# A change to a kernel

A Trainium2 kernel in Tile for eight cores. Each change is traced through the code before it is run; then its result is given, and at the end why.

## The inputs

From the reference program:

~~~python
kernel_name = 'mk_seq_preln_d2_jaxref_r8_2ea513'
~~~

The reference program's inputs, by name, type and shape, before any split over the cores:

~~~text
L0_attn_x: bfloat16 [2, 1024, 128]
L0_attn_Wg: bfloat16 [128, 128]
L0_attn_bg: bfloat16 [128]
L0_attn_Wv: bfloat16 [128, 128]
L0_attn_bv: bfloat16 [128]
L0_attn_Wd: bfloat16 [128, 128]
L0_attn_bd: bfloat16 [128]
L0_ffn_norm_scale: bfloat16 [128]
L0_ffn_w_router: bfloat16 [8, 128]
L0_ffn_w_up: bfloat16 [8, 512, 128]
L0_ffn_w_down: bfloat16 [8, 128, 256]
L1_attn_Wqkv: bfloat16 [1536, 128]
L1_attn_Wo: bfloat16 [128, 512]
L1_ffn_Wr: bfloat16 [128, 8]
L1_ffn_br: bfloat16 [8]
L1_ffn_W1: bfloat16 [8, 128, 512]
L1_ffn_b1: bfloat16 [8, 512]
L1_ffn_W2: bfloat16 [8, 512, 128]
L1_ffn_b2: bfloat16 [8, 128]
~~~

## The kernel

This version passes the check below.

~~~python
import numpy as np
import ml_dtypes
from contextlib import ExitStack
from concourse import mybir
import concourse.bass as bass
F32 = mybir.dt.float32
BF = mybir.dt.bfloat16
U32 = mybir.dt.uint32
ACT = mybir.ActivationFunctionType
ALU = mybir.AluOpType
AX = mybir.AxisListType
ENG = mybir.EngineType
G8 = [list(range(8))]
ALL = ("core_a", "core_b", "hbm")
def input_shard_spec():
    return {
        "L0_attn_x": ("core_a", ("core_b", "hbm"), None),
        "L0_ffn_w_up": (ALL, None, None),
        "L0_ffn_w_down": (ALL, None, None),
        "L1_attn_Wqkv": (ALL, None),
    }
def _const_bf():
    ident = np.eye(128)
    tri = np.triu(np.ones((128, 128)))
    T, D = 1024, 64
    pos = np.arange(T, dtype=np.float32)[:, None]
    div = np.exp(np.arange(0, D, 2, dtype=np.float32) * np.float32(-np.log(10000.0) / D))
    ang = pos * div
    pe = np.stack([np.sin(ang), np.cos(ang)], axis=-1).reshape(T, D)
    peT = np.concatenate([pe.T, pe.T], axis=0)
    a = np.concatenate([ident, 0.5 * ident, tri], axis=1).astype(ml_dtypes.bfloat16)
    return a, peT.astype(ml_dtypes.bfloat16)
def _core_table():
    t = np.zeros((8, 24), np.float32)
    for r in range(8):
        for s in range(8):
            m = 1.0 if (s // 4 == r // 4 and s > r) else 0.0
            t[r, s] = m
            t[r, 8 + s] = 1.0 - m
            t[r, 16 + s] = 1.0 if s // 4 == r // 4 else 0.0
    return t
def kernel(tc, ins, outs):
    with ExitStack() as es:
        es.enter_context(tc.manual_schedule(engines={ENG.PE, ENG.Activation, ENG.DVE}))
        _body(tc, ins, outs, es)
def _body(tc, ins, outs, es):
    nc = tc.nc
    P = es.enter_context(tc.sbuf_pool(name="sb", bufs=1))
    W2 = es.enter_context(tc.sbuf_pool(name="rot", bufs=3))
    cbf, pet = _const_bf()
    cbf_d = nc.inline_tensor(cbf, name="cbf")
    pet_d = nc.inline_tensor(pet, name="pet")
    ct_d = nc.inline_tensor(_core_table(), name="ctab")
    x = P.tile([128, 2, 128], BF, name="x")
    nc.sync.dma_start(out=x[:], in_=ins["L0_attn_x"].rearrange("b (p t) d -> p (b t) d", t=2))
    wup = P.tile([128, 2, 2, 128], BF, name="wup")
    nc.sync.dma_start(out=wup[:], in_=ins["L0_ffn_w_up"].rearrange("o (g p j) d -> p (o g) j d", g=2, p=128))
    cb = P.tile([128, 384], BF, name="cb")
    nc.sync.dma_start(out=cb[:], in_=cbf_d[:, :])
    wg3 = P.tile([128, 3, 128], BF, name="wg3")
    brow = P.tile([1, 4, 128], BF, name="brow")
    for i, k in enumerate(["L0_attn_bd", "L0_attn_bg", "L0_attn_bv"]):
        nc.gpsimd.dma_start(out=brow[:, i, :], in_=ins[k][:].unsqueeze(0))
    for i, k in enumerate(["L0_attn_Wd", "L0_attn_Wg", "L0_attn_Wv"]):
        nc.sync.dma_start(out=wg3[:, i, :], in_=ins[k][:, :])
    wdn = P.tile([128, 256], BF, name="wdn")
    nc.sync.dma_start(out=wdn[:], in_=ins["L0_ffn_w_down"].rearrange("o d f -> (o d) f"))
    pid = nc.gpsimd.partition_id()
    ct = P.tile([128, 24], F32, name="ct")
    nc.gpsimd.dma_start(out=ct[:], in_=ct_d[bass.ds(pid, 1), :].to_broadcast([128, 24]))
    nc.sync.dma_start(out=brow[:, 3, :], in_=ins["L0_ffn_norm_scale"][:].unsqueeze(0))
    wr0 = P.tile([8, 128], BF, name="wr0")
    nc.sync.dma_start(out=wr0[:], in_=ins["L0_ffn_w_router"][:, :])
    wqkv = P.tile([96, 2, 128], BF, name="wqkv")
    nc.sync.dma_start(out=wqkv[:], in_=ins["L1_attn_Wqkv"].rearrange("(p j) d -> p j d", j=2))
    wo = P.tile([128, 512], BF, name="wo")
    nc.sync.dma_start(out=wo[:], in_=ins["L1_attn_Wo"][:, :])
    wr1 = P.tile([128, 8], BF, name="wr1")
    nc.sync.dma_start(out=wr1[:], in_=ins["L1_ffn_Wr"][:, :])
    br1 = P.tile([1, 8], BF, name="br1")
    nc.sync.dma_start(out=br1[:], in_=ins["L1_ffn_br"][:].unsqueeze(0))
    b1r = P.tile([8, 512], BF, name="b1r")
    nc.sync.dma_start(out=b1r[:], in_=ins["L1_ffn_b1"][:, :])
    b2r = P.tile([1, 8, 128], BF, name="b2r")
    nc.sync.dma_start(out=b2r[:], in_=ins["L1_ffn_b2"][:, :].unsqueeze(0))
    pe = P.tile([128, 1024], BF, name="pe")
    w1 = P.tile([128, 8, 512], BF, name="w1")
    w2 = P.tile([128, 8, 4, 128], BF, name="w2")
    ident = cb[:, 0:128]
    hident = cb[:, 128:256]
    tri = cb[:, 256:384]
    eps5 = P.tile([128, 1], F32, name="eps5")
    nc.vector.memset(eps5[:], 1e-5)
    eps11 = P.tile([128, 1], F32, name="eps11")
    nc.vector.memset(eps11[:], 1e-11)
    ones = P.tile([128, 1], BF, name="ones")
    nc.vector.memset(ones[:], 1.0)
    orow = P.tile([1, 128], BF, name="orow")
    nc.vector.memset(orow[:], 1.0)
    hrow = P.tile([1, 1], BF, name="hrow")
    nc.vector.memset(hrow[:], 0.5)
    qrt = P.tile([1, 1], BF, name="qrt")
    nc.vector.memset(qrt[:], 0.25)
    zeros = P.tile([128, 256], BF, name="zeros")
    nc.vector.memset(zeros[:], 0.0)
    wz = P.tile([128, 512], BF, name="wz")
    nc.vector.memset(wz[:], 0.0)
    iot = P.tile([128, 8], F32, name="iot")
    for e in range(8):
        nc.vector.memset(iot[:, e : e + 1], float(e))
    Q = P.tile([128, 1024], BF, name="Q")
    KZ = [P.tile([128, 1024], BF, name="KZ%d" % b) for b in range(2)]
    V = P.tile([128, 16, 65], BF, name="V")
    junk = P.tile([128, 4], F32, name="junk")
    def preload(fn, after):
        nc.scalar.activation(junk[:, 0:1], after, fn, scale=0.0)
    def stats(src, tag):
        st = P.tile([128, 2, 6], F32, name="st" + tag)
        mv = P.tile([128, 2, 2], F32, name="mv" + tag)
        for t in range(2):
            nc.vector.bn_stats(st[:, t, :], src[:, t, :])
        for t in range(2):
            nc.vector.bn_aggr(mv[:, t, :], st[:, t, :])
        return mv
    def root(mv, tag, eps, scale=1.0):
        sd = P.tile([128, 2], F32, name="sd" + tag)
        nc.scalar.activation(sd[:], mv[:, :, 1], ACT.Sqrt, bias=eps[:], scale=scale)
        return sd
    def inv(sd, tag):
        rs = P.tile([128, 2], F32, name="rs" + tag)
        nc.vector.reciprocal(rs[:], sd[:])
        return rs
    def normalize(dst, src, mv, rs, eng=None):
        for t in range(2):
            (eng or nc.vector).tensor_scalar(dst[:, t, :], src[:, t, :], mv[:, t, 0:1], rs[:, t : t + 1], ALU.subtract, ALU.mult)
    def flip2(ps, src):
        for t in range(2):
            nc.tensor.transpose(ps[:, t, :], src[:, t, :], ident)
    with tc.psum_pool(name="psA", bufs=1) as pa:
        pwm = pa.tile([128, 256], F32, name="pwm")
        def warm(n, cols=256, to=None):
            for _ in range(n):
                nc.tensor.matmul((pwm if to is None else to)[:, 0:cols], lhsT=wz[:, 0:128], rhs=wz[:, 0:cols], start=True, stop=True)
        preload(ACT.Sqrt, eps5[:])
        mvA = stats(x, "A")
        sdA = root(mvA, "A", eps5)
        preload(ACT.Silu, sdA[:, 0:1])
        rsA = inv(sdA, "A")
        xa = P.tile([128, 2, 128], BF, name="xa")
        normalize(xa, x, mvA, rsA)
        pw = pa.tile([128, 4, 128], BF, name="pw", tag="pw")
        for g in range(2):
            for j in range(2):
                nc.tensor.transpose(pw[:, g * 2 + j, :], wup[:, g, j, :], ident)
        wmu = P.tile([128, 512], BF, name="wmu")
        nc.scalar.copy(wmu[:], pw[:].rearrange("p a b -> p (a b)"))
        wall = P.tile([128, 8, 512], BF, name="wall")
        with tc.collective(replica_groups=G8, shared_outs=[wall[:]], sems=1) as cc:
            n = cc.remote_dma_broadcast_einops(wall[:], wmu[:], remote_sem=cc.sems[0], repeat="R p f -> S p R f")
            cc.wait_inc(cc.sems[0], n, acquire=[wall[:]])
        ptA = pa.tile([128, 2, 128], BF, name="ptA", tag="pt")
        flip2(ptA, xa)
        xaT = P.tile([128, 256], BF, name="xaT")
        nc.vector.tensor_copy(xaT[:].rearrange("d (p t) -> d t p", t=2), ptA[:])
        pb = pa.tile([128, 4], F32, name="pb", tag="pb")
        for i, r in enumerate((hrow, hrow, orow)):
            nc.tensor.matmul(pb[:, i : i + 1], lhsT=brow[:, i, :], rhs=r[:, 0:1], start=True, stop=True)
        bcol = P.tile([128, 3], F32, name="bcol")
        nc.vector.tensor_copy(bcol[:], pb[:, 0:3])
        gts = []
        pg3 = []
        for i in range(3):
            pg = pa.tile([128, 256], F32, name="pg%d" % i)
            nc.tensor.matmul(pg[:], lhsT=wg3[:, i, :], rhs=xaT[:], start=True, stop=True)
            pg3.append(pg)
        for i, sc in enumerate((0.5, 0.5, 1.0)):
            tg = P.tile([128, 256], F32 if i == 0 else BF, name="tg%d" % i)
            nc.scalar.activation(tg[:], pg3[i][:], ACT.Tanh, bias=bcol[:, i : i + 1], scale=sc)
            gts.append(tg)
        td, tg, tv = gts
        preload(ACT.Sqrt, tv[:, 0:1])
        pwd = pa.tile([128, 2, 128], BF, name="pwd", tag="pt")
        for j in range(2):
            nc.tensor.transpose(pwd[:, j, :], wdn[:].rearrange("d (p j) -> d j p", j=2)[:, j, :], ident)
        wmd = P.tile([128, 256], BF, name="wmd")
        nc.vector.tensor_copy(wmd[:], pwd[:].rearrange("p a b -> p (a b)"))
        a = P.tile([128, 256], F32, name="a")
        nc.vector.tensor_scalar(a[:], td[:], 0.499, 0.5, ALU.mult, ALU.add)
        Pp = P.tile([128, 256], BF, name="Pp")
        nc.vector.tensor_tensor_scan(Pp[:], a[:], zeros[:], 1.0, ALU.mult, ALU.add)
        xs = P.tile([128, 256], BF, name="xs")
        nc.vector.scalar_tensor_tensor(xs[:], tg[:], 1.0, tv[:], ALU.add, ALU.mult)
        ssrc = P.tile([128, 8, 2], F32, name="ssrc")
        nc.vector.scalar_tensor_tensor(ssrc[:, :, 0], ct[:, 0:8], Pp[:, 255:256], ct[:, 8:16], ALU.mult, ALU.add)
        hl = P.tile([128, 256], BF, name="hl")
        nc.vector.tensor_tensor_scan(hl[:], a[:], xs[:], 0.0, ALU.mult, ALU.add)
        nc.vector.tensor_scalar(ssrc[:, :, 1], ct[:, 0:8], hl[:, 255:256], None, ALU.mult)
        srcv = P.tile([128, 8, 2], F32, name="srcv")
        with tc.collective(replica_groups=G8, shared_outs=[srcv[:]], sems=1) as cc:
            n = cc.remote_dma_broadcast_einops(srcv[:], ssrc[:], remote_sem=cc.sems[0], rearrange="R p S c -> S p R c")
            cc.wait_inc(cc.sems[0], n, acquire=[srcv[:]])
        wdall = P.tile([128, 8, 256], BF, name="wdall")
        with tc.collective(replica_groups=G8, shared_outs=[wdall[:]], sems=1) as cc:
            n = cc.remote_dma_broadcast_einops(wdall[:], wmd[:], remote_sem=cc.sems[0], repeat="R p f -> S p R f")
            cc.wait_inc(cc.sems[0], n, acquire=[wdall[:]])
        po = pa.tile([64, 8, 128], BF, name="po", tag="pw")
        for h in range(8):
            nc.tensor.transpose(po[:, h, :], wo[:, h * 64 : h * 64 + 64], ident)
        pq = pa.tile([128, 2, 96], BF, name="pq", tag="pt")
        for j in range(2):
            nc.tensor.transpose(pq[:, j, :], wqkv[:, j, :], ident[0:96, 0:96])
        woT = P.tile([64, 8, 128], BF, name="woT")
        nc.vector.tensor_copy(woT[:], po[:])
        px = pa.tile([128, 2, 128], F32, name="px", tag="pg0")
        hlv = hl[:].rearrange("e (p t) -> e t p", t=2)
        ppv = Pp[:].rearrange("e (p t) -> e t p", t=2)
        for t in range(2):
            nc.tensor.matmul(px[:, t, :], lhsT=hlv[:, t, :], rhs=hident, start=(t == 0), stop=False)
        hin = P.tile([128, 8], F32, name="hin")
        hini = nc.vector.tensor_tensor_scan(hin[:], srcv[:, :, 0], srcv[:, :, 1], 0.0, ALU.mult, ALU.add)
        for wdst, wsrc in (
            (pe[:], pet_d[:, :]),
            (w1[:], ins["L1_ffn_W1"].rearrange("e d f -> d e f")),
            (w2[:], ins["L1_ffn_W2"].rearrange("e (p j) d -> p e j d", j=4)),
        ):
            dma = nc.sync.dma_start(out=wdst, in_=wsrc)
            tc.add_manual_dep(dma.ins, hini.ins.name, mybir.DependencyInfo(mybir.DependencyClass.Sync, mybir.DependencyReason.DATA), reason="bulk load after the scan exchange")
        dg = P.tile([128, 128], BF, name="dg")
        nc.vector.tensor_scalar(dg[:], hident, hin[:, 7:8], None, ALU.mult)
        for t in range(2):
            nc.tensor.matmul(px[:, t, :], lhsT=ppv[:, t, :], rhs=dg[:], start=False, stop=(t == 1))
        x1 = P.tile([128, 2, 128], F32, name="x1")
        nc.vector.tensor_tensor(x1[:], px[:], x[:], ALU.add)
        pm = pa.tile([128, 48], BF, name="pm", tag="pb")
        nc.tensor.transpose(pm[:, 0:8], wr0[:], ident[0:8, 0:8])
        for j in range(4):
            nc.tensor.transpose(pm[:, 8 + 8 * j : 16 + 8 * j], b1r[:].rearrange("e (p j) -> e j p", j=4)[:, j, :], ident[0:8, 0:8])
        pns = pa.tile([128, 1], F32, name="pns", tag="pg1")
        nc.tensor.matmul(pns[:], lhsT=brow[:, 3, :], rhs=orow[:, 0:1], start=True, stop=True)
        warm(12)
        mvB = stats(x1, "B")
        sdX = root(mvB, "X", eps11, scale=1.0 + 1e-6)
        sdB = root(mvB, "B", eps5)
        preload(ACT.Silu, sdB[:, 0:1])
        wqkT = P.tile([128, 192], BF, name="wqkT")
        nc.vector.tensor_copy(wqkT[:].rearrange("d (p j) -> d j p", j=2), pq[:])
        rsX = inv(sdX, "X")
        xn = P.tile([128, 2, 128], BF, name="xn")
        normalize(xn, x1, mvB, rsX)
        ptB = pa.tile([128, 2, 128], BF, name="ptB", tag="pt")
        flip2(ptB, xn)
        rsB = inv(sdB, "B")
        nscol = P.tile([128, 1], F32, name="nscol")
        nc.vector.tensor_copy(nscol[:], pns[:])
        wrT = P.tile([128, 8], BF, name="wrT")
        nc.vector.tensor_copy(wrT[:], pm[:, 0:8])
        xnT = P.tile([128, 2, 128], BF, name="xnT")
        nc.vector.tensor_scalar(xnT[:], ptB[:], nscol[:], None, ALU.mult)
        psr = pa.tile([128, 2, 8], F32, name="psr", tag="pg1")
        for t in range(2):
            nc.tensor.matmul(psr[:, t, :], lhsT=xnT[:, t, :], rhs=wrT[:], start=True, stop=True)
        mx = P.tile([128, 2, 8], F32, name="mx")
        ix = P.tile([128, 2, 8], U32, name="ix")
        rsc = P.tile([128, 2, 8], F32, name="rsc")
        nc.vector.tensor_copy(rsc[:], psr[:])
        for t in range(2):
            nc.vector.max(mx[:, t, :], rsc[:, t, :])
        dl = P.tile([128, 2], F32, name="dl")
        nc.vector.tensor_tensor(dl[:], mx[:, :, 0], mx[:, :, 1], ALU.subtract)
        for t in range(2):
            nc.vector.max_index(ix[:, t, :], mx[:, t, :], rsc[:, t, :])
        b1T = P.tile([128, 4, 8], F32, name="b1T")
        nc.vector.tensor_copy(b1T[:].rearrange("p j e -> p (j e)"), pm[:, 8:40])
        wr1f = P.tile([128, 8], F32, name="wr1f")
        nc.vector.tensor_scalar(wr1f[:], wr1[:], 1.0 / 1024.0, None, ALU.mult)
        tdl = P.tile([128, 2], F32, name="tdl")
        ixf = P.tile([128, 2, 8], F32, name="ixf")
        wt = P.tile([128, 2, 2], F32, name="wt")
        oh = P.tile([128, 2, 2, 8], F32, name="oh")
        we = P.tile([128, 2, 8], F32, name="we")
        nc.vector.tensor_copy(ixf[:], ix[:])
        for k in range(2):
            nc.vector.tensor_tensor(oh[:, k], iot[:].unsqueeze(1).to_broadcast([128, 2, 8]), ixf[:, :, k : k + 1].to_broadcast([128, 2, 8]), ALU.is_equal)
        def router_tail():
            nc.scalar.activation(tdl[:], dl[:], ACT.Tanh, scale=0.5)
            nc.gpsimd.tensor_scalar(wt[:, 0, :], tdl[:], 0.5, 0.5, ALU.mult, ALU.add)
            nc.gpsimd.tensor_scalar(wt[:, 1, :], tdl[:], -0.5, 0.5, ALU.mult, ALU.add)
            for k in range(2):
                nc.gpsimd.tensor_tensor(oh[:, k], oh[:, k], wt[:, k, :].unsqueeze(2).to_broadcast([128, 2, 8]), ALU.mult)
            nc.gpsimd.tensor_tensor(we[:], oh[:, 0], oh[:, 1], ALU.add)
    base = P.tile([128, 2, 128], F32, name="base")
    with tc.psum_pool(name="psB", bufs=1, reuse_waits="tile") as pb_:
        pacc = pb_.tile([128, 2, 128], F32, name="pacc")
        xnTf = xnT[:].rearrange("d t p -> d (t p)")
        def up(e):
            pg = pb_.tile([128, 2, 256], F32, name="pgt", tag="pgt", bufs=3)
            pu = pb_.tile([128, 2, 256], F32, name="pu", tag="pu", bufs=2)
            for j in range(2):
                nc.tensor.matmul(pg[:, j, :], lhsT=wall[:, e, (2 + j) * 128 : (3 + j) * 128], rhs=xnTf, start=True, stop=True)
            for j in range(2):
                nc.tensor.matmul(pu[:, j, :], lhsT=wall[:, e, j * 128 : (j + 1) * 128], rhs=xnTf, start=True, stop=True)
            sg = W2.tile([128, 2, 256], BF, name="sg", bufs=4)
            nc.scalar.activation(sg[:], pg[:], ACT.Silu)
            return pu, sg
        def glu(pu, sg):
            h = W2.tile([128, 2, 256], BF, name="h", bufs=4)
            nc.vector.tensor_tensor(h[:], pu[:], sg[:], ALU.mult)
            return h
        def down(e, h):
            py = pb_.tile([128, 2, 128], F32, name="py", tag="py", bufs=2)
            for t in range(2):
                for j in range(2):
                    nc.tensor.matmul(py[:, t, :], lhsT=h[:, j, t * 128 : (t + 1) * 128], rhs=wdall[:, e, j * 128 : (j + 1) * 128], start=(j == 0), stop=(j == 1))
            return py
        def scale(e, py):
            y = W2.tile([128, 2, 128], BF, name="y", bufs=4)
            for t in range(2):
                if t == 1 and e in (1, 2, 4, 5, 7):
                    nc.vector.tensor_scalar(y[:, t, :], py[:, t, :], we[:, t, e : e + 1], None, ALU.mult)
                else:
                    nc.scalar.activation(y[:, t, :], py[:, t, :], ACT.Copy, scale=we[:, t, e : e + 1])
            return y
        def acc(e, y):
            nc.tensor.matmul(pacc[:].rearrange("p t d -> p (t d)"), lhsT=ident, rhs=y[:].rearrange("p t d -> p (t d)"), start=(e == 0), stop=(e == 7))
        us, hs, pys, ys = {}, {}, {}, {}
        for s in range(11):
            if s < 8:
                us[s] = up(s)
            if s == 0:
                router_tail()
                normalize(base, x1, mvB, rsB, eng=nc.gpsimd)
                nc.gpsimd.tensor_tensor(base[:], base[:], x1[:], ALU.add)
            if 1 <= s < 9:
                hs[s - 1] = glu(*us[s - 1])
                pys[s - 1] = down(s - 1, hs[s - 1])
            if 2 <= s < 10:
                ys[s - 2] = scale(s - 2, pys[s - 2])
            if s >= 3:
                acc(s - 3, ys[s - 3])
        x2 = P.tile([128, 2, 128], F32, name="x2")
        nc.vector.tensor_tensor(x2[:], pacc[:], base[:], ALU.add)
    preload(ACT.Sqrt, ys[7][:, 0, 0:1])
    nc.gpsimd.memset(KZ[0][64:128, :], 0.0)
    nc.gpsimd.memset(KZ[1][0:64, :], 0.0)
    nc.gpsimd.memset(V[:, :, 64:65], 1.0)
    xall = P.tile([128, 8, 256], BF, name="xall")
    xcT = P.tile([128, 256], BF, name="xcT")
    mvC = stats(x2, "C")
    sdC = root(mvC, "C", eps5)
    preload(ACT.Exp, sdC[:, 0:1])
    rsC = inv(sdC, "C")
    xc = P.tile([128, 2, 128], BF, name="xc")
    normalize(xc, x2, mvC, rsC)
    attT = P.tile([64, 2, 1024], BF, name="attT")
    arx = P.tile([64, 8, 256], BF, name="arx")
    with tc.psum_pool(name="psC", bufs=2, reuse_waits="tile") as pc:
        pwc = pc.tile([128, 512], F32, name="pwc", tag="po")
        ptC = pc.tile([128, 2, 128], BF, name="ptC", tag="pt2")
        warm(10, to=pwc)
        flip2(ptC, xc)
        nc.vector.tensor_copy(xcT[:].rearrange("d (p t) -> d t p", t=2), ptC[:])
        with tc.collective(replica_groups=G8, shared_outs=[xall[:]], sems=1) as cc:
            n = cc.remote_dma_broadcast_einops(xall[:], xcT[:], remote_sem=cc.sems[0], repeat="R p f -> S p R f")
            cc.wait_inc(cc.sems[0], n, acquire=[xall[:]])
        warm(12, to=pwc)
        xf = xall[:].rearrange("d r c -> d (r c)")
        def proj(pk, w0, c):
            nc.tensor.matmul(pk, lhsT=ident, rhs=pe[:, c * 512 : c * 512 + 512], start=True, stop=False)
            for b in range(2):
                nc.tensor.matmul(pk[b * 64 : b * 64 + 64, :], lhsT=wqkT[:, w0 : w0 + 64], rhs=xf[:, b * 1024 + c * 512 : b * 1024 + c * 512 + 512], start=False, stop=True)
        def vproj(b):
            pv = pc.tile([128, 8, 64], F32, name="pv", tag="po")
            for i in range(8):
                nc.tensor.matmul(pv[:, i, :], lhsT=xf[:, b * 1024 + i * 128 : b * 1024 + (i + 1) * 128], rhs=wqkT[:, 128:192], start=True, stop=True)
            nc.vector.tensor_copy(V[:, b * 8 : b * 8 + 8, 0:64], pv[:])
        kk = pc.tile([128, 1024], F32, name="kk", tag="ps")
        qq = pc.tile([128, 1024], F32, name="qq", tag="ps")
        q0 = pc.tile([128, 512], F32, name="q0", tag="pt2")
        proj(kk[:, 0:512], 64, 0)
        proj(qq[:, 0:512], 0, 1)
        proj(kk[:, 512:1024], 64, 1)
        proj(q0[:], 0, 0)
        nc.scalar.copy(KZ[0][0:64, 0:512], kk[0:64, 0:512])
        nc.vector.tensor_copy(Q[:, 512:1024], qq[:, 0:512])
        nc.scalar.copy(KZ[0][0:64, 512:1024], kk[0:64, 512:1024])
        nc.vector.tensor_copy(KZ[1][64:128, 0:512], kk[64:128, 0:512])
        nc.vector.tensor_copy(KZ[1][64:128, 512:1024], kk[64:128, 512:1024])
        vproj(0)
        vproj(1)
        units = [(qt, b) for qt in range(7, -1, -1) for b in range(2)]
        sps = {}
        pts = {}
        pos = {}
        def scores(u):
            qt, b = units[u]
            ps = pc.tile([128, 1024], F32, name="ps", tag="ps")
            for kt in range(qt + 1):
                nc.tensor.matmul(ps[:, kt * 128 : kt * 128 + 128], lhsT=KZ[b][:, kt * 128 : kt * 128 + 128], rhs=Q[:, qt * 128 : qt * 128 + 128], start=True, stop=True)
            sps[u] = ps
        def expo(u):
            qt, b = units[u]
            ps = sps.pop(u)
            W = (qt + 1) * 128
            pt_ = W2.tile([128, 1024], BF, name="PT", bufs=4)
            nc.scalar.activation(pt_[:, 0:W], ps[:, 0:W], ACT.Exp, scale=0.125)
            nc.vector.tensor_tensor(pt_[:, W - 128 : W], pt_[:, W - 128 : W], tri, ALU.mult)
            pts[u] = pt_
        def attend(u):
            qt, b = units[u]
            pt_ = pts.pop(u)
            if b == 0:
                pos[qt] = pc.tile([128, 2, 65], F32, name="po", tag="po")
            o = pos[qt]
            for kt in range(qt + 1):
                nc.tensor.matmul(o[:, b, :], lhsT=pt_[:, kt * 128 : kt * 128 + 128], rhs=V[:, b * 8 + kt, :], start=(kt == 0), stop=(kt == qt))
        def fin(qt):
            o = pos.pop(qt)
            rden = W2.tile([128, 2], F32, name="rden")
            nc.vector.reciprocal(rden[:], o[:, :, 64])
            att = W2.tile([128, 2, 64], BF, name="att")
            nc.vector.tensor_tensor(att[:], o[:, :, 0:64], rden[:].unsqueeze(2).to_broadcast([128, 2, 64]), ALU.mult)
            return att
        def flip(qt, att):
            pt2 = pc.tile([64, 2, 128], BF, name="pt2", tag="pt2")
            for b in range(2):
                nc.tensor.transpose(pt2[:, b, :], att[:, b, :], ident)
            nc.vector.tensor_copy(attT[:, :, qt * 128 : qt * 128 + 128], pt2[:])
        scores(0)
        scores(1)
        atts = {}
        for u in range(16):
            expo(u)
            if u == 0:
                nc.vector.tensor_copy(Q[:, 0:512], q0[:])
            if u + 2 < 16:
                scores(u + 2)
            if u >= 1:
                attend(u - 1)
            if u >= 2 and u % 2 == 0:
                atts[units[u - 1][0]] = fin(units[u - 1][0])
            if u >= 3 and u % 2 == 1:
                flip(units[u - 2][0], atts[units[u - 2][0]])
        attend(15)
        preload(ACT.Sqrt, rsC[:, 0:1])
        flip(0, fin(0))
        with tc.collective(replica_groups=G8, shared_outs=[arx[:]], sems=1) as cc:
            n = cc.remote_dma_broadcast_einops(arx[:], attT[:].rearrange("f b (s c) -> f (b s) c", s=4), remote_sem=cc.sems[0], rearrange="R f S c -> S f R c")
            cc.wait_inc(cc.sems[0], n, acquire=[arx[:]])
    with tc.psum_pool(name="psD", bufs=1, reuse_waits="tile") as pd:
        pwd_ = pd.tile([128, 256], F32, name="pwd_")
        pp_ = pd.tile([128, 2, 128], F32, name="pp_")
        warm(9, to=pwd_)
        arv = arx[:].rearrange("f r (p t) -> f r t p", t=2)
        for t in range(2):
            for h in range(8):
                nc.tensor.matmul(pp_[:, t, :], lhsT=arv[:, h, t, :], rhs=woT[:, h, :], start=(h == 0), stop=(h == 7))
        warm(10, to=pwd_)
        x3 = P.tile([128, 2, 128], F32, name="x3")
        nc.vector.tensor_tensor(x3[:], pp_[:], x2[:], ALU.add)
        mvD = stats(x3, "D")
        sdD = root(mvD, "D", eps5)
        rsD = inv(sdD, "D")
        xh = P.tile([128, 2, 128], BF, name="xh")
        normalize(xh, x3, mvD, rsD)
        pxs = pd.tile([128, 1], F32, name="pxs")
        for t in range(2):
            nc.tensor.matmul(pxs[:], lhsT=xh[:, t, :], rhs=ones[:], start=(t == 0), stop=(t == 1))
        xsum = P.tile([128, 1], F32, name="xsum")
        nc.vector.tensor_copy(xsum[:], pxs[:])
        psc = pd.tile([1, 8], F32, name="psc")
        nc.tensor.matmul(psc[:], lhsT=qrt[:], rhs=br1[:], start=True, stop=False)
        ptD = pd.tile([128, 2, 128], BF, name="ptD")
        flip2(ptD, xh)
        nc.tensor.matmul(psc[:], lhsT=xsum[:], rhs=wr1f[:], start=False, stop=True)
        scs = P.tile([1, 8, 8], F32, name="scs")
        nc.vector.tensor_tensor(scs[:], psc[:].unsqueeze(1).to_broadcast([1, 8, 8]), ct[0:1, 16:24].unsqueeze(2).to_broadcast([1, 8, 8]), ALU.mult)
        scr = P.tile([1, 8, 8], F32, name="scr")
        with tc.collective(replica_groups=G8, shared_outs=[scr[:]], sems=1) as cc:
            n = cc.remote_dma_broadcast_einops(scr[:], scs[:], remote_sem=cc.sems[0], rearrange="R p S e -> S p R e")
            cc.wait_inc(cc.sems[0], n, acquire=[scr[:]])
        warm(10, to=pwd_)
        xhT = P.tile([128, 2, 128], BF, name="xhT")
        nc.vector.tensor_copy(xhT[:], ptD[:])
        sc = P.tile([1, 8], F32, name="sc")
        nc.vector.reduce_sum(sc[:], scr[:].rearrange("p r e -> p e r"), axis=AX.X)
        mx1 = P.tile([1, 8], F32, name="mx1")
        ix1 = P.tile([1, 8], U32, name="ix1")
        nc.vector.max(mx1[:], sc[:])
        nc.vector.max_index(ix1[:], mx1[:], sc[:])
        rp = nc.tensor.value_load(ix1[0:1, 0:1], min_val=0, max_val=7)
        ra = nc.scalar.value_load(ix1[0:1, 0:1], min_val=0, max_val=7)
        rv = nc.vector.value_load(ix1[0:1, 0:1], min_val=0, max_val=7)
        hT = P.tile([128, 4, 256], BF, name="hT")
        xhf = xhT[:].rearrange("d t p -> d (t p)")
        pf = pd.tile([128, 2, 128], F32, name="pf")
        for j in range(4):
            ph = pd.tile([128, 256], F32, name="ph", tag="ph", bufs=2)
            nc.tensor.matmul(ph[:], lhsT=w1[:, bass.ds(rp, 1), :].rearrange("d o (p j) -> d (o j) p", j=4)[:, j, :], rhs=xhf, start=True, stop=True)
            if j % 2 == 0:
                nc.scalar.activation(hT[:, j, :], ph[:], ACT.Relu, bias=b1T[:, j, bass.ds(ra, 1)])
            else:
                nc.vector.tensor_scalar(hT[:, j, :], ph[:], b1T[:, j, bass.ds(rv, 1)], 0.0, ALU.add, ALU.max)
        for t in range(2):
            nc.tensor.matmul(pf[:, t, :], lhsT=orow[:], rhs=b2r[:, bass.ds(rp, 1), :].rearrange("p o d -> p (o d)"), start=(t == 0), stop=False)
        for j in range(4):
            for t in range(2):
                nc.tensor.matmul(pf[:, t, :], lhsT=hT[:, j, t * 128 : (t + 1) * 128], rhs=w2[:, bass.ds(rp, 1), j, :].rearrange("p o d -> p (o d)"), start=False, stop=(j == 3 and t == 1))
        ob = P.tile([128, 256], BF, name="ob")
        nc.vector.tensor_tensor(ob[:].rearrange("p (t d) -> p t d", t=2), pf[:], x3[:], ALU.add)
        oall = P.tile([128, 8, 256], BF, name="oall")
        with tc.collective(replica_groups=G8, shared_outs=[oall[:]], sems=1) as cc:
            n = cc.remote_dma_broadcast_einops(oall[:], ob[:], remote_sem=cc.sems[0], repeat="R p f -> S p R f")
            cc.wait_inc(cc.sems[0], n, acquire=[oall[:]])
        nc.sync.dma_start(
            out=outs[0].rearrange("b (r p t) d -> p (b r) t d", p=128, t=2),
            in_=oall[:].rearrange("p r (t d) -> p r t d", t=2),
        )
~~~

## The check

Each version is built for the chip and then run in the instruction-level simulator with its race detector on. The run must end, and the outputs must be finite and agree with the reference within bounds. A version can fail by a data race, a semaphore race, a deadlock, NaN or inf, wrong values, a read of memory that it has not written, or a refusal by the build. The simulator fills memory that was never written with NaN and refuses most reads of bytes that still belong to an earlier tile. Tile gives a tile its slot at its first write; tiles of one tag take their slots in the order in which the code first writes them, while other ready work may be reordered; a deadlock over slots is found when the kernel is built.

## Change 1, to the kernel above

~~~diff
--- before.py
+++ after.py
@@ -29,7 +29,8 @@
     pe = np.stack([np.sin(ang), np.cos(ang)], axis=-1).reshape(T, D)
     peT = np.concatenate([pe.T, pe.T], axis=0)
     a = np.concatenate([ident, 0.5 * ident, tri], axis=1).astype(ml_dtypes.bfloat16)
-    return a, peT.astype(ml_dtypes.bfloat16)
+    sel = np.repeat(np.eye(8), 128, axis=1).astype(ml_dtypes.bfloat16)
+    return a, sel, peT.astype(ml_dtypes.bfloat16)
 def _core_table():
     t = np.zeros((8, 24), np.float32)
     for r in range(8):
@@ -47,8 +48,9 @@
     nc = tc.nc
     P = es.enter_context(tc.sbuf_pool(name="sb", bufs=1))
     W2 = es.enter_context(tc.sbuf_pool(name="rot", bufs=3))
-    cbf, pet = _const_bf()
+    cbf, sel_c, pet = _const_bf()
     cbf_d = nc.inline_tensor(cbf, name="cbf")
+    sel_d = nc.inline_tensor(sel_c, name="selc")
     pet_d = nc.inline_tensor(pet, name="pet")
     ct_d = nc.inline_tensor(_core_table(), name="ctab")
     x = P.tile([128, 2, 128], BF, name="x")
@@ -83,6 +85,8 @@
     nc.sync.dma_start(out=b1r[:], in_=ins["L1_ffn_b1"][:, :])
     b2r = P.tile([1, 8, 128], BF, name="b2r")
     nc.sync.dma_start(out=b2r[:], in_=ins["L1_ffn_b2"][:, :].unsqueeze(0))
+    sel = P.tile([8, 8, 128], BF, name="sel")
+    nc.sync.dma_start(out=sel[:].rearrange("k e d -> k (e d)"), in_=sel_d[:, :])
     pe = P.tile([128, 1024], BF, name="pe")
     w1 = P.tile([128, 8, 512], BF, name="w1")
     w2 = P.tile([128, 8, 4, 128], BF, name="w2")
@@ -109,7 +113,7 @@
     for e in range(8):
         nc.vector.memset(iot[:, e : e + 1], float(e))
     Q = P.tile([128, 1024], BF, name="Q")
-    KZ = [P.tile([128, 1024], BF, name="KZ%d" % b) for b in range(2)]
+    K = P.tile([128, 1024], BF, name="K")
     V = P.tile([128, 16, 65], BF, name="V")
     junk = P.tile([128, 4], F32, name="junk")
     def preload(fn, after):
@@ -155,9 +159,11 @@
         wmu = P.tile([128, 512], BF, name="wmu")
         nc.scalar.copy(wmu[:], pw[:].rearrange("p a b -> p (a b)"))
         wall = P.tile([128, 8, 512], BF, name="wall")
-        with tc.collective(replica_groups=G8, shared_outs=[wall[:]], sems=1) as cc:
-            n = cc.remote_dma_broadcast_einops(wall[:], wmu[:], remote_sem=cc.sems[0], repeat="R p f -> S p R f")
-            cc.wait_inc(cc.sems[0], n, acquire=[wall[:]])
+        wdall = P.tile([128, 8, 256], BF, name="wdall")
+        srcv = P.tile([128, 8, 2], F32, name="srcv")
+        cca = tc.collective(replica_groups=G8, shared_outs=[wall[:], srcv[:], wdall[:]], sems=3)
+        cc = cca.__enter__()
+        nw = cc.remote_dma_broadcast_einops(wall[:], wmu[:], remote_sem=cc.sems[0], repeat="R p f -> S p R f")
         ptA = pa.tile([128, 2, 128], BF, name="ptA", tag="pt")
         flip2(ptA, xa)
         xaT = P.tile([128, 256], BF, name="xaT")
@@ -179,11 +185,6 @@
             gts.append(tg)
         td, tg, tv = gts
         preload(ACT.Sqrt, tv[:, 0:1])
-        pwd = pa.tile([128, 2, 128], BF, name="pwd", tag="pt")
-        for j in range(2):
-            nc.tensor.transpose(pwd[:, j, :], wdn[:].rearrange("d (p j) -> d j p", j=2)[:, j, :], ident)
-        wmd = P.tile([128, 256], BF, name="wmd")
-        nc.vector.tensor_copy(wmd[:], pwd[:].rearrange("p a b -> p (a b)"))
         a = P.tile([128, 256], F32, name="a")
         nc.vector.tensor_scalar(a[:], td[:], 0.499, 0.5, ALU.mult, ALU.add)
         Pp = P.tile([128, 256], BF, name="Pp")
@@ -195,14 +196,17 @@
         hl = P.tile([128, 256], BF, name="hl")
         nc.vector.tensor_tensor_scan(hl[:], a[:], xs[:], 0.0, ALU.mult, ALU.add)
         nc.vector.tensor_scalar(ssrc[:, :, 1], ct[:, 0:8], hl[:, 255:256], None, ALU.mult)
-        srcv = P.tile([128, 8, 2], F32, name="srcv")
-        with tc.collective(replica_groups=G8, shared_outs=[srcv[:]], sems=1) as cc:
-            n = cc.remote_dma_broadcast_einops(srcv[:], ssrc[:], remote_sem=cc.sems[0], rearrange="R p S c -> S p R c")
-            cc.wait_inc(cc.sems[0], n, acquire=[srcv[:]])
-        wdall = P.tile([128, 8, 256], BF, name="wdall")
-        with tc.collective(replica_groups=G8, shared_outs=[wdall[:]], sems=1) as cc:
-            n = cc.remote_dma_broadcast_einops(wdall[:], wmd[:], remote_sem=cc.sems[0], repeat="R p f -> S p R f")
-            cc.wait_inc(cc.sems[0], n, acquire=[wdall[:]])
+        ns = cc.remote_dma_broadcast_einops(srcv[:], ssrc[:], remote_sem=cc.sems[1], rearrange="R p S c -> S p R c")
+        pwd = pa.tile([128, 2, 128], BF, name="pwd", tag="pt")
+        for j in range(2):
+            nc.tensor.transpose(pwd[:, j, :], wdn[:].rearrange("d (p j) -> d j p", j=2)[:, j, :], ident)
+        wmd = P.tile([128, 256], BF, name="wmd")
+        nc.scalar.copy(wmd[:], pwd[:].rearrange("p a b -> p (a b)"))
+        nd = cc.remote_dma_broadcast_einops(wdall[:], wmd[:], remote_sem=cc.sems[2], repeat="R p f -> S p R f")
+        cc.wait_inc(cc.sems[1], ns, acquire=[srcv[:]])
+        cc.wait_inc(cc.sems[0], nw, acquire=[wall[:]])
+        cc.wait_inc(cc.sems[2], nd, acquire=[wdall[:]])
+        cca.__exit__(None, None, None)
         po = pa.tile([64, 8, 128], BF, name="po", tag="pw")
         for h in range(8):
             nc.tensor.transpose(po[:, h, :], wo[:, h * 64 : h * 64 + 64], ident)
@@ -269,79 +273,94 @@
         nc.vector.tensor_tensor(dl[:], mx[:, :, 0], mx[:, :, 1], ALU.subtract)
         for t in range(2):
             nc.vector.max_index(ix[:, t, :], mx[:, t, :], rsc[:, t, :])
+        tdl = P.tile([128, 2], F32, name="tdl")
+        ixf = P.tile([128, 2, 8], F32, name="ixf")
+        oh = P.tile([128, 2, 2, 8], BF, name="oh")
+        osum = P.tile([128, 2, 8], BF, name="osum")
+        odif = P.tile([128, 2, 8], BF, name="odif")
+        we = P.tile([128, 2, 8], BF, name="we")
+        nc.vector.tensor_copy(ixf[:], ix[:])
+        for t in range(2):
+            for k in range(2):
+                nc.vector.tensor_scalar(oh[:, k, t, :], iot[:], ixf[:, t, k : k + 1], 0.5, ALU.is_equal, ALU.mult)
+        nc.vector.tensor_tensor(osum[:], oh[:, 0], oh[:, 1], ALU.add)
+        nc.vector.tensor_tensor(odif[:], oh[:, 0], oh[:, 1], ALU.subtract)
         b1T = P.tile([128, 4, 8], F32, name="b1T")
         nc.vector.tensor_copy(b1T[:].rearrange("p j e -> p (j e)"), pm[:, 8:40])
-        wr1f = P.tile([128, 8], F32, name="wr1f")
-        nc.vector.tensor_scalar(wr1f[:], wr1[:], 1.0 / 1024.0, None, ALU.mult)
-        tdl = P.tile([128, 2], F32, name="tdl")
-        ixf = P.tile([128, 2, 8], F32, name="ixf")
-        wt = P.tile([128, 2, 2], F32, name="wt")
-        oh = P.tile([128, 2, 2, 8], F32, name="oh")
-        we = P.tile([128, 2, 8], F32, name="we")
-        nc.vector.tensor_copy(ixf[:], ix[:])
-        for k in range(2):
-            nc.vector.tensor_tensor(oh[:, k], iot[:].unsqueeze(1).to_broadcast([128, 2, 8]), ixf[:, :, k : k + 1].to_broadcast([128, 2, 8]), ALU.is_equal)
-        def router_tail():
-            nc.scalar.activation(tdl[:], dl[:], ACT.Tanh, scale=0.5)
-            nc.gpsimd.tensor_scalar(wt[:, 0, :], tdl[:], 0.5, 0.5, ALU.mult, ALU.add)
-            nc.gpsimd.tensor_scalar(wt[:, 1, :], tdl[:], -0.5, 0.5, ALU.mult, ALU.add)
-            for k in range(2):
-                nc.gpsimd.tensor_tensor(oh[:, k], oh[:, k], wt[:, k, :].unsqueeze(2).to_broadcast([128, 2, 8]), ALU.mult)
-            nc.gpsimd.tensor_tensor(we[:], oh[:, 0], oh[:, 1], ALU.add)
     base = P.tile([128, 2, 128], F32, name="base")
+    xe = P.tile([128, 8, 256], BF, name="xe")
+    wbs = P.tile([128, 8, 256], BF, name="wbs")
+    wr1f = P.tile([128, 8], F32, name="wr1f")
     with tc.psum_pool(name="psB", bufs=1, reuse_waits="tile") as pb_:
         pacc = pb_.tile([128, 2, 128], F32, name="pacc")
         xnTf = xnT[:].rearrange("d t p -> d (t p)")
-        def up(e):
-            pg = pb_.tile([128, 2, 256], F32, name="pgt", tag="pgt", bufs=3)
-            pu = pb_.tile([128, 2, 256], F32, name="pu", tag="pu", bufs=2)
+        normalize(base, x1, mvB, rsB, eng=nc.gpsimd)
+        nc.gpsimd.tensor_tensor(base[:], base[:], x1[:], ALU.add)
+        def gate(e):
+            pg = pb_.tile([128, 2, 256], F32, name="pgt", tag="pgt", bufs=2)
             for j in range(2):
                 nc.tensor.matmul(pg[:, j, :], lhsT=wall[:, e, (2 + j) * 128 : (3 + j) * 128], rhs=xnTf, start=True, stop=True)
+            sg = W2.tile([128, 2, 256], BF, name="sg", bufs=6)
+            nc.scalar.activation(sg[:], pg[:], ACT.Silu)
+            return sg
+        def wbc(q):
+            pw2 = pb_.tile([128, 2, 256], F32, name="pwb", tag="pwb", bufs=2)
+            for i in range(2):
+                nc.tensor.matmul(pw2[:, i, :], lhsT=sel[:, 2 * q + i, :], rhs=weT[:], start=True, stop=True)
+            return pw2
+        def up(e):
+            pu = pb_.tile([128, 2, 256], F32, name="pu", tag="pu", bufs=3)
             for j in range(2):
-                nc.tensor.matmul(pu[:, j, :], lhsT=wall[:, e, j * 128 : (j + 1) * 128], rhs=xnTf, start=True, stop=True)
-            sg = W2.tile([128, 2, 256], BF, name="sg", bufs=4)
-            nc.scalar.activation(sg[:], pg[:], ACT.Silu)
-            return pu, sg
+                nc.tensor.matmul(pu[:, j, :], lhsT=wall[:, e, j * 128 : (j + 1) * 128], rhs=xe[:, e, :], start=True, stop=True)
+            return pu
         def glu(pu, sg):
             h = W2.tile([128, 2, 256], BF, name="h", bufs=4)
             nc.vector.tensor_tensor(h[:], pu[:], sg[:], ALU.mult)
             return h
         def down(e, h):
-            py = pb_.tile([128, 2, 128], F32, name="py", tag="py", bufs=2)
             for t in range(2):
                 for j in range(2):
-                    nc.tensor.matmul(py[:, t, :], lhsT=h[:, j, t * 128 : (t + 1) * 128], rhs=wdall[:, e, j * 128 : (j + 1) * 128], start=(j == 0), stop=(j == 1))
-            return py
-        def scale(e, py):
-            y = W2.tile([128, 2, 128], BF, name="y", bufs=4)
-            for t in range(2):
-                if t == 1 and e in (1, 2, 4, 5, 7):
-                    nc.vector.tensor_scalar(y[:, t, :], py[:, t, :], we[:, t, e : e + 1], None, ALU.mult)
-                else:
-                    nc.scalar.activation(y[:, t, :], py[:, t, :], ACT.Copy, scale=we[:, t, e : e + 1])
-            return y
-        def acc(e, y):
-            nc.tensor.matmul(pacc[:].rearrange("p t d -> p (t d)"), lhsT=ident, rhs=y[:].rearrange("p t d -> p (t d)"), start=(e == 0), stop=(e == 7))
-        us, hs, pys, ys = {}, {}, {}, {}
-        for s in range(11):
-            if s < 8:
-                us[s] = up(s)
-            if s == 0:
-                router_tail()
-                normalize(base, x1, mvB, rsB, eng=nc.gpsimd)
-                nc.gpsimd.tensor_tensor(base[:], base[:], x1[:], ALU.add)
-            if 1 <= s < 9:
-                hs[s - 1] = glu(*us[s - 1])
-                pys[s - 1] = down(s - 1, hs[s - 1])
-            if 2 <= s < 10:
-                ys[s - 2] = scale(s - 2, pys[s - 2])
-            if s >= 3:
-                acc(s - 3, ys[s - 3])
+                    nc.tensor.matmul(pacc[:, t, :], lhsT=h[:, j, t * 128 : (t + 1) * 128], rhs=wdall[:, e, j * 128 : (j + 1) * 128], start=(e == 0 and t == 0 and j == 0), stop=(e == 7 and t == 1 and j == 1))
+        sgs, us, hs = {}, {}, {}
+        sgs[0] = gate(0)
+        nc.scalar.activation(tdl[:], dl[:], ACT.Tanh, scale=0.5)
+        sgs[1] = gate(1)
+        for t in range(2):
+            nc.vector.scalar_tensor_tensor(we[:, t, :], odif[:, t, :], tdl[:, t : t + 1], osum[:, t, :], ALU.mult, ALU.add)
+        sgs[2] = gate(2)
+        pwt = pb_.tile([8, 2, 128], BF, name="pwt", tag="pu", bufs=3)
+        flip2(pwt, we)
+        weT = P.tile([8, 256], BF, name="weT")
+        nc.vector.tensor_copy(weT[:], pwt[:].rearrange("e t p -> e (t p)"))
+        wb0 = wbc(0)
+        sgs[3] = gate(3)
+        wb1 = wbc(1)
+        for e in range(2):
+            nc.vector.tensor_tensor(xe[:, e, :], wb0[:, e, :], xnTf, ALU.mult)
+        nc.scalar.copy(wbs[:, 2:4, :], wb1[:])
+        for e in range(2, 4):
+            nc.gpsimd.tensor_tensor(xe[:, e, :], wbs[:, e, :], xnTf, ALU.mult)
+        us[0] = up(0)
+        us[1] = up(1)
+        wbt = {}
+        for e in range(8):
+            hs[e] = glu(us[e], sgs[e])
+            if e + 4 < 8:
+                sgs[e + 4] = gate(e + 4)
+            if e in (0, 2):
+                q = 2 + e // 2
+                wbt[q] = wbc(q)
+                nc.scalar.copy(wbs[:, 2 * q : 2 * q + 2, :], wbt[q][:])
+                for k in range(2 * q, 2 * q + 2):
+                    nc.gpsimd.tensor_tensor(xe[:, k, :], wbs[:, k, :], xnTf, ALU.mult)
+            if e == 1:
+                nc.vector.tensor_scalar(wr1f[:], wr1[:], 1.0 / 1024.0, None, ALU.mult)
+            if e + 2 < 8:
+                us[e + 2] = up(e + 2)
+            down(e, hs[e])
         x2 = P.tile([128, 2, 128], F32, name="x2")
         nc.vector.tensor_tensor(x2[:], pacc[:], base[:], ALU.add)
-    preload(ACT.Sqrt, ys[7][:, 0, 0:1])
-    nc.gpsimd.memset(KZ[0][64:128, :], 0.0)
-    nc.gpsimd.memset(KZ[1][0:64, :], 0.0)
+    preload(ACT.Sqrt, sgs[7][:, 0, 0:1])
     nc.gpsimd.memset(V[:, :, 64:65], 1.0)
     xall = P.tile([128, 8, 256], BF, name="xall")
     xcT = P.tile([128, 256], BF, name="xcT")
@@ -362,57 +381,62 @@
         with tc.collective(replica_groups=G8, shared_outs=[xall[:]], sems=1) as cc:
             n = cc.remote_dma_broadcast_einops(xall[:], xcT[:], remote_sem=cc.sems[0], repeat="R p f -> S p R f")
             cc.wait_inc(cc.sems[0], n, acquire=[xall[:]])
-        warm(12, to=pwc)
         xf = xall[:].rearrange("d r c -> d (r c)")
-        def proj(pk, w0, c):
-            nc.tensor.matmul(pk, lhsT=ident, rhs=pe[:, c * 512 : c * 512 + 512], start=True, stop=False)
-            for b in range(2):
-                nc.tensor.matmul(pk[b * 64 : b * 64 + 64, :], lhsT=wqkT[:, w0 : w0 + 64], rhs=xf[:, b * 1024 + c * 512 : b * 1024 + c * 512 + 512], start=False, stop=True)
-        def vproj(b):
+        kk = pc.tile([128, 1024], F32, name="kk", tag="ps")
+        qq = pc.tile([128, 1024], F32, name="qq", tag="ps")
+        for c in range(2):
+            for dst in (kk, qq):
+                nc.tensor.matmul(dst[:, c * 512 : c * 512 + 512], lhsT=ident, rhs=pe[:, c * 512 : c * 512 + 512], start=True, stop=False)
+        warm(8, to=pwc)
+        for c in range(2):
+            for dst, w0 in ((kk, 64), (qq, 0)):
+                for b in range(2):
+                    nc.tensor.matmul(dst[b * 64 : b * 64 + 64, c * 512 : c * 512 + 512], lhsT=wqkT[:, w0 : w0 + 64], rhs=xf[:, b * 1024 + c * 512 : b * 1024 + c * 512 + 512], start=False, stop=True)
+        nc.scalar.copy(K[:, 0:512], kk[:, 0:512])
+        nc.vector.tensor_copy(Q[:, 0:512], qq[:, 0:512])
+        nc.vector.tensor_copy(K[:, 512:1024], kk[:, 512:1024])
+        nc.vector.tensor_copy(Q[:, 512:1024], qq[:, 512:1024])
+        for b in range(2):
             pv = pc.tile([128, 8, 64], F32, name="pv", tag="po")
             for i in range(8):
                 nc.tensor.matmul(pv[:, i, :], lhsT=xf[:, b * 1024 + i * 128 : b * 1024 + (i + 1) * 128], rhs=wqkT[:, 128:192], start=True, stop=True)
             nc.vector.tensor_copy(V[:, b * 8 : b * 8 + 8, 0:64], pv[:])
-        kk = pc.tile([128, 1024], F32, name="kk", tag="ps")
-        qq = pc.tile([128, 1024], F32, name="qq", tag="ps")
-        q0 = pc.tile([128, 512], F32, name="q0", tag="pt2")
-        proj(kk[:, 0:512], 64, 0)
-        proj(qq[:, 0:512], 0, 1)
-        proj(kk[:, 512:1024], 64, 1)
-        proj(q0[:], 0, 0)
-        nc.scalar.copy(KZ[0][0:64, 0:512], kk[0:64, 0:512])
-        nc.vector.tensor_copy(Q[:, 512:1024], qq[:, 0:512])
-        nc.scalar.copy(KZ[0][0:64, 512:1024], kk[0:64, 512:1024])
-        nc.vector.tensor_copy(KZ[1][64:128, 0:512], kk[64:128, 0:512])
-        nc.vector.tensor_copy(KZ[1][64:128, 512:1024], kk[64:128, 512:1024])
-        vproj(0)
-        vproj(1)
-        units = [(qt, b) for qt in range(7, -1, -1) for b in range(2)]
+        units = []
+        for qt in (3, 7, 1, 6, 0, 5, 2, 4):
+            units.append((qt, 0, min(qt + 1, 4)))
+            if qt >= 4:
+                units.append((qt, 4, qt + 1))
+        NU = len(units)
         sps = {}
         pts = {}
         pos = {}
+        atts = {}
         def scores(u):
-            qt, b = units[u]
-            ps = pc.tile([128, 1024], F32, name="ps", tag="ps")
-            for kt in range(qt + 1):
-                nc.tensor.matmul(ps[:, kt * 128 : kt * 128 + 128], lhsT=KZ[b][:, kt * 128 : kt * 128 + 128], rhs=Q[:, qt * 128 : qt * 128 + 128], start=True, stop=True)
+            qt, k0, k1 = units[u]
+            ps = pc.tile([128, 2, 512], F32, name="ps", tag="ps")
+            for kt in range(k0, k1):
+                for b in range(2):
+                    nc.tensor.matmul(ps[:, b, (kt - k0) * 128 : (kt - k0) * 128 + 128], lhsT=K[b * 64 : b * 64 + 64, kt * 128 : kt * 128 + 128], rhs=Q[b * 64 : b * 64 + 64, qt * 128 : qt * 128 + 128], start=True, stop=True)
             sps[u] = ps
         def expo(u):
-            qt, b = units[u]
+            qt, k0, k1 = units[u]
             ps = sps.pop(u)
-            W = (qt + 1) * 128
-            pt_ = W2.tile([128, 1024], BF, name="PT", bufs=4)
-            nc.scalar.activation(pt_[:, 0:W], ps[:, 0:W], ACT.Exp, scale=0.125)
-            nc.vector.tensor_tensor(pt_[:, W - 128 : W], pt_[:, W - 128 : W], tri, ALU.mult)
+            w = (k1 - k0) * 128
+            pt_ = W2.tile([128, 2, 512], BF, name="PT", bufs=4)
+            nc.scalar.activation(pt_[:, :, 0:w], ps[:, :, 0:w], ACT.Exp, scale=0.125)
+            if k1 == qt + 1:
+                eng = nc.vector if u >= NU - 2 else nc.gpsimd
+                eng.tensor_tensor(pt_[:, :, w - 128 : w], pt_[:, :, w - 128 : w], tri.unsqueeze(1).to_broadcast([128, 2, 128]), ALU.mult)
             pts[u] = pt_
         def attend(u):
-            qt, b = units[u]
+            qt, k0, k1 = units[u]
             pt_ = pts.pop(u)
-            if b == 0:
+            if k0 == 0:
                 pos[qt] = pc.tile([128, 2, 65], F32, name="po", tag="po")
             o = pos[qt]
-            for kt in range(qt + 1):
-                nc.tensor.matmul(o[:, b, :], lhsT=pt_[:, kt * 128 : kt * 128 + 128], rhs=V[:, b * 8 + kt, :], start=(kt == 0), stop=(kt == qt))
+            for kt in range(k0, k1):
+                for b in range(2):
+                    nc.tensor.matmul(o[:, b, :], lhsT=pt_[:, b, (kt - k0) * 128 : (kt - k0) * 128 + 128], rhs=V[:, b * 8 + kt, :], start=(kt == 0 and b == 0), stop=(kt == qt and b == 1))
         def fin(qt):
             o = pos.pop(qt)
             rden = W2.tile([128, 2], F32, name="rden")
@@ -427,28 +451,32 @@
             nc.vector.tensor_copy(attT[:, :, qt * 128 : qt * 128 + 128], pt2[:])
         scores(0)
         scores(1)
-        atts = {}
-        for u in range(16):
+        ready = []
+        for u in range(NU):
             expo(u)
-            if u == 0:
-                nc.vector.tensor_copy(Q[:, 0:512], q0[:])
-            if u + 2 < 16:
+            if u + 2 < NU:
                 scores(u + 2)
+            if ready:
+                qt = ready.pop()
+                flip(qt, atts.pop(qt))
             if u >= 1:
                 attend(u - 1)
-            if u >= 2 and u % 2 == 0:
-                atts[units[u - 1][0]] = fin(units[u - 1][0])
-            if u >= 3 and u % 2 == 1:
-                flip(units[u - 2][0], atts[units[u - 2][0]])
-        attend(15)
+                qt, k0, k1 = units[u - 1]
+                if k1 == qt + 1:
+                    atts[qt] = fin(qt)
+                    ready.append(qt)
+        attend(NU - 1)
         preload(ACT.Sqrt, rsC[:, 0:1])
-        flip(0, fin(0))
+        for qt in ready:
+            flip(qt, atts[qt])
+        qt = units[NU - 1][0]
+        flip(qt, fin(qt))
         with tc.collective(replica_groups=G8, shared_outs=[arx[:]], sems=1) as cc:
             n = cc.remote_dma_broadcast_einops(arx[:], attT[:].rearrange("f b (s c) -> f (b s) c", s=4), remote_sem=cc.sems[0], rearrange="R f S c -> S f R c")
             cc.wait_inc(cc.sems[0], n, acquire=[arx[:]])
     with tc.psum_pool(name="psD", bufs=1, reuse_waits="tile") as pd:
         pwd_ = pd.tile([128, 256], F32, name="pwd_")
-        pp_ = pd.tile([128, 2, 128], F32, name="pp_")
+        pp_ = pd.tile([128, 2, 128], F32, name="pp_", tag="pp")
         warm(9, to=pwd_)
         arv = arx[:].rearrange("f r (p t) -> f r t p", t=2)
         for t in range(2):
@@ -462,12 +490,12 @@
         rsD = inv(sdD, "D")
         xh = P.tile([128, 2, 128], BF, name="xh")
         normalize(xh, x3, mvD, rsD)
-        pxs = pd.tile([128, 1], F32, name="pxs")
+        pxs = pd.tile([128, 1], F32, name="pxs", tag="sm")
         for t in range(2):
             nc.tensor.matmul(pxs[:], lhsT=xh[:, t, :], rhs=ones[:], start=(t == 0), stop=(t == 1))
         xsum = P.tile([128, 1], F32, name="xsum")
         nc.vector.tensor_copy(xsum[:], pxs[:])
-        psc = pd.tile([1, 8], F32, name="psc")
+        psc = pd.tile([1, 8], F32, name="psc", tag="sm")
         nc.tensor.matmul(psc[:], lhsT=qrt[:], rhs=br1[:], start=True, stop=False)
         ptD = pd.tile([128, 2, 128], BF, name="ptD")
         flip2(ptD, xh)
@@ -492,9 +520,9 @@
         rv = nc.vector.value_load(ix1[0:1, 0:1], min_val=0, max_val=7)
         hT = P.tile([128, 4, 256], BF, name="hT")
         xhf = xhT[:].rearrange("d t p -> d (t p)")
-        pf = pd.tile([128, 2, 128], F32, name="pf")
+        pf = pd.tile([128, 2, 128], F32, name="pf", tag="pp")
         for j in range(4):
-            ph = pd.tile([128, 256], F32, name="ph", tag="ph", bufs=2)
+            ph = pd.tile([128, 256], F32, name="ph", tag="ph", bufs=4)
             nc.tensor.matmul(ph[:], lhsT=w1[:, bass.ds(rp, 1), :].rearrange("d o (p j) -> d (o j) p", j=4)[:, j, :], rhs=xhf, start=True, stop=True)
             if j % 2 == 0:
                 nc.scalar.activation(hT[:, j, :], ph[:], ACT.Relu, bias=b1T[:, j, bass.ds(ra, 1)])
@@ -508,10 +536,12 @@
         ob = P.tile([128, 256], BF, name="ob")
         nc.vector.tensor_tensor(ob[:].rearrange("p (t d) -> p t d", t=2), pf[:], x3[:], ALU.add)
         oall = P.tile([128, 8, 256], BF, name="oall")
-        with tc.collective(replica_groups=G8, shared_outs=[oall[:]], sems=1) as cc:
-            n = cc.remote_dma_broadcast_einops(oall[:], ob[:], remote_sem=cc.sems[0], repeat="R p f -> S p R f")
-            cc.wait_inc(cc.sems[0], n, acquire=[oall[:]])
-        nc.sync.dma_start(
-            out=outs[0].rearrange("b (r p t) d -> p (b r) t d", p=128, t=2),
-            in_=oall[:].rearrange("p r (t d) -> p r t d", t=2),
-        )
+        half = [slice(0, 64), slice(64, 128)]
+        ov = outs[0].rearrange("b (r p t) d -> p (b r) t d", p=128, t=2)
+        with tc.collective(replica_groups=G8, shared_outs=[oall[:]], sems=2) as cc:
+            for i, hs_ in enumerate(half):
+                n = cc.remote_dma_broadcast_einops(oall[hs_], ob[hs_], remote_sem=cc.sems[i], repeat="R p f -> S p R f")
+            for i, hs_ in enumerate(half):
+                cc.wait_inc(cc.sems[i], n, acquire=[oall[hs_]])
+        for hs_ in half:
+            nc.sync.dma_start(out=ov[hs_], in_=oall[hs_].rearrange("p r (t d) -> p r t d", t=2))
~~~

### Trace

1. Hunks in order.
- `sel` constant [8,1024], its DRAM copy, tile `sel[8,8,128]` and one sync DMA.
- `KZ` pair becomes one `K`.
- Three early collectives become one, entered by hand, `sems=3`: `wall` on sems[0], `srcv` on sems[1], `wdall` on sems[2]. `pwd`/`wmd` move later and the copy goes to ScalarE.
- Router: `oh` halves, `osum`, `odif`, `we` in bf16; `wt` goes; `wr1f` moves.
- MoE: weight goes onto the up input (`xe`). Tags: `pgt` 2, `pwb` 2, `pu` 3 (`pwt` joins), `pacc`; `py` and `y` go.
- Attention: 64-row operands, `ps[128,2,512]`, 12 units, new start flags, mask mostly on GpSimd.
- psD: tags `pp`, `sm`, `ph` bufs=4.
- Output: halves on two semaphores, two stores.

2. `sel`. `np.repeat(np.eye(8), 128, axis=1)` puts ones in row k, columns 128k to 128k+127, so `sel[k,e,d]` is 1 only for k==e. With `lhsT=sel[:, 2*q+i, :]` [8,128] and `rhs=weT[:]` [8,256] the product is row e of `weT` on all 128 partitions. The DMA shapes are both [8,1024].

3. Merged collective. Can one wait be met by another send's increments? Each send names its own semaphore: `cc.sems[0]`, `[1]`, `[2]`, with counts `nw`, `ns`, `nd` used on the matching wait. All three sends precede the first wait, so no core waits before issuing what its peers need. The removed waits (wall, srcv, wdall) all reappear with the same `acquire`, before the first reads (`hini`, `gate(0)`, `down(0)`). The three tiles are created before `__enter__`, and `cca.__exit__` follows the last wait. How the collective treats instructions traced inside it is not printed; nothing visible contradicts it.

4. `pwd` under tag `pt`, one slot: order of first writes is ptA, pwd, pq, ptB. ptA is read by the `xaT` copy, pwd by `nc.scalar.copy(wmd...)`, pq by `wqkT`. Every reader comes before the next writer's need, and no engine order is reversed. ScalarE may read PSUM.

5. Router arithmetic. `oh` is 0.5 at each chosen index. `we = odif*tdl + osum`: first choice 0.5·t+0.5, second −0.5·t+0.5, the old weights. `tensor_scalar` with a [P,1] scalar and an immediate has the form of the `hT` line. `flip2(pwt, we)` turns [128,8] into [8,128] per t, bf16 in and out, filling [8,2,128]. Is `pwt`'s 8-partition output pair-safe? Each run is 128 two-byte elements, even and aligned.

6. Scaling the up branch: old result is w·(down(silu(g)·u)); new is down(silu(g)·up(w·xn)). Up and down are linear and carry no bias, so they agree apart from bf16 rounding of `we` and `xe`, which replaces the rounding of `y`.

7. psB banks: pacc 1, pgt 2, pwb 2, pu 3, total 8. `pw2` is 2·256·4 = 2048 B, one bank. Its two `start=True` matmuls share a bank, but neither accumulates later, so clearing bits loses nothing.

8. Slot cycle in psB? TensorE order: gate0, gate1, gate2 (slot 0 after silu0), pwt (pu slot 0), wbc0, gate3, wbc1, up0 (slot 1), up1 (slot 2). ScalarE: silu0, tanh, silu1, silu2, silu3, copy of wb1. VectorE: we, weT, xe0, xe1.
 - e=0: glu0; gate4 waits silu2; wbc2 takes wb0's slot after xe0 and xe1; up2 takes pwt's slot after `weT` and needs xe2 from GpSimd, which needs the wb1 copy. That chain ends at wbc1, earlier on TensorE. Then down0 after glu0.
 - e=2: gate6 writes sg6 into the sixth-buffer rotation's slot 0, free after glu0; wbc3 takes wb1's slot, whose copy is done; up4 needs xe4 from e=0.
 - e=7: glu7, down7 only.
 All waits point backwards. Closed.

9. GpSimd operands: `wbs`, `xnTf`, `xe` are SBUF; PSUM `wb0` is read by VectorE beside an SBUF input. `wbs[:, 0:2]` is never written; is it read? The GpSimd loops use e=2..7 only, so no.

10. `pacc`: one start at e=0,t=0,j=0. The Trainium skill's PSUM page says first_mm clears the bits of the whole bank and a later matmul without it overwrites where clear, so t=1's first matmul overwrites, then both halves add. No other start hits that bank. `x2` reads after the e=7 stop.

11. kk/qq: four identity starts into four separate banks, then `warm(8, to=pwc)` in another bank, then the 64-column matmuls add on covered columns. psC banks: ps 2·2, po 2, pt2 2, total 8. `pv` follows pwc in tag po; the second pv needs pwc released after warm, earlier on TensorE.

12. Row tiles: b=0 reads partitions 0-63, b=1 partitions 64-127. Different row tiles of one tiling mode must not write one bank and quadrant at the same time, and TensorE issue order alone would not cover it. `ps[:, b, ...]` is 512 fp32 per b, exactly one bank each, so b=0 and b=1 never share a bank. A slot's next use waits for the Exp read.

13. Units: (3,0,4),(7,0,4),(7,4,8),(1,0,2),(6,0,4),(6,4,7),(0,0,1),(5,0,4),(5,4,6),(2,0,3),(4,0,4),(4,4,5); NU=12. u=1: attend(0) finishes qt 3; u=2 flips 3, attend(1) opens po for 7; u=3 attend(2) ends it. u=11: flips 2, attend(10) does not finish. After the loop `ready` is empty, attend(11), flip(4). All eight columns of `attT` are written. At most two po tiles are live. The mask hits block kt=qt whenever `k1 == qt+1`; Exp writes and matmuls read the same 0:w.

14. attend: start only at kt=0,b=0 clears the bank; b=1,kt=0 overwrites on clear bits; the second unit of qt≥4 has kt=4 and no start, so it accumulates. Stop at kt=qt,b=1.

15. psD: pwd_ 1, pp 1, sm 1, ptD 1, ph 4, total 8. psc's first write waits for the xsum copy, which needs only earlier pxs matmuls; pf waits for x3's read of pp_. No loop back.

16. Output: halves [64,8,256] from [64,256]; equal shapes, so reusing the last `n` for both waits fits. Each has its own semaphore, and each store reads the half acquired. `ov[hs_]` matches partition, row, t, d.

17. SBUF growth: xe and wbs 4 KiB each, sel 2, sg 2, less K and y; small beside 208 KiB.

18. Weighing: no definite fault found. The riskiest new access is the paired row-tile writes in `scores`, closed by `ps = pc.tile([128, 2, 512], F32...)` giving each b its bank. What remains is the unseen handling of a hand-entered collective and slightly different rounding. The forecast is a pass.

Verdict before the run: it passes the check (chance of passing: 80 in 100).

### Result

The version passed the check.

## Why change 1 passed

A near version deadlocked:

~~~text
concourse.bass_interp.DeadlockException: Deadlock detected!
Core 0, ins I-352, BassTilePoolBoundary (release boundary of pool psA) from kernel.py::143 deadlocked waiting for instruction I-388, InstTensorCopy from kernel.py::334 to complete in instruction I-352
Core 0, ins I-352, BassTilePoolBoundary (release boundary of pool psA) from kernel.py::143 deadlocked waiting for instruction I-1090, BassTileRelease from test.py::544 to start in instruction I-352
Core 0, ins I-358, BassTilePoolBoundary (alloc boundary of pool psB) from kernel.py::293 deadlocked waiting for instruction I-352, BassTilePoolBoundary (release boundary of pool psA) from kernel.py::143 to start in instruction I-358
[cut]
~~~

From that version to this one:

~~~diff
--- before.py
+++ after.py
@@ -286,8 +286,9 @@
         nc.vector.tensor_tensor(osum[:], oh[:, 0], oh[:, 1], ALU.add)
         nc.vector.tensor_tensor(odif[:], oh[:, 0], oh[:, 1], ALU.subtract)
+        b1T = P.tile([128, 4, 8], F32, name="b1T")
+        nc.vector.tensor_copy(b1T[:].rearrange("p j e -> p (j e)"), pm[:, 8:40])
     base = P.tile([128, 2, 128], F32, name="base")
     xe = P.tile([128, 8, 256], BF, name="xe")
     wbs = P.tile([128, 8, 256], BF, name="wbs")
-    b1T = P.tile([128, 4, 8], F32, name="b1T")
     wr1f = P.tile([128, 8], F32, name="wr1f")
     with tc.psum_pool(name="psB", bufs=1, reuse_waits="tile") as pb_:
@@ -332,5 +333,4 @@
         weT = P.tile([8, 256], BF, name="weT")
         nc.vector.tensor_copy(weT[:], pwt[:].rearrange("e t p -> e (t p)"))
-        nc.vector.tensor_copy(b1T[:].rearrange("p j e -> p (j e)"), pm[:, 8:40])
         wb0 = wbc(0)
         sgs[3] = gate(3)
~~~

The easiest place to break is the last read of a psA tile. `pm` belongs to psA (`tag="pb"`), and `b1T` is copied from `pm[:, 8:40]`. In the passing version that `nc.vector.tensor_copy` stands inside the `with tc.psum_pool(name="psA", bufs=1)` block, after `odif` and before `base`, so it precedes the pool's release.

The near version issued the same copy after `weT`, inside psB. Its message reads as a ring: the release boundary of psA waits for I-388, an `InstTensorCopy`, and the alloc boundary of psB waits for psA's release. I-388 is the `b1T` copy: the message puts it at kernel.py::334, which is the removed line of the hunk that starts at line 332, and it is the only copy the two versions place differently. It stood on VectorE behind the `weT` copy, which reads `pwt`, a psB tile. VectorE's order is fixed by `manual_schedule`, so the copy cannot pass `weT`. `weT` needs psB, psB needs psA released, and psA needs the copy.

The deciding rule comes from the message and the code: a pool's release waits for every reader of its tiles, so a reader queued behind work of a pool that follows on the same bytes closes a ring. In the passing version the copy waits on nothing of psB, and nothing after the block reads `pm`, `psr`, `pns` or another psA tile.

On a chip. No chip run of this version is shown, and a pass in the simulator leaves that open.

The trace in hindsight. The forecast was right, but no step decided it: step 8 looked for a cycle among psB's own slots, and the psA release before psB was never examined, nor was the `b1T` copy's place.

Step 4 says "order of first writes is ptA, pwd, pq, ptB", which the code bears out. Step 8 says "gate6 writes sg6 into the sixth-buffer rotation's slot 0, free after glu0": six `sg` buffers put sg6 in slot 0, so it holds. Step 13's 12 units recount correctly.



The pass settles step 3's doubt for the simulator: the collective entered by hand builds and runs.

To carry over. When work moves from one PSUM pool's block into the next, check that no read of the earlier pool's tiles is queued on an in-order engine behind an instruction that needs the later pool.
